# A change to a kernel

A Trainium2 kernel in raw Bass. Each change is traced through the code before it is run; then its result is given, and at the end why.

## The kernel

This version passes the check below.

~~~python
from contextlib import ExitStack
import concourse.bass as bass
from concourse import mybir
F32 = mybir.dt.float32
F32R = mybir.dt.float32r
F16 = mybir.dt.float16
I32 = mybir.dt.int32
U32 = mybir.dt.uint32
ALU = mybir.AluOpType
ACT = mybir.ActivationFunctionType
P = 128
QUAD = 32
ONE_HOT = (0, 2, 4, 6, 7, 8, 9)
def runs(fields):
    out, i = [], 0
    while i < len(fields):
        step = fields[i + 1] - fields[i] if i + 1 < len(fields) else 1
        n = 1
        while i + n < len(fields) and fields[i + n] - fields[i + n - 1] == step:
            n += 1
        out.append((i, fields[i], step, n))
        i += n
    return out
def dlrm_tower(nc, dense, ids, tables, w_top1, b_top1, w_top2, b_top2, w_top3, out):
    B, D = dense.shape
    F = ids.shape[1]
    N = F + 1
    T = B // P
    H1, H2 = w_top1.shape[1], w_top2.shape[1]
    O1, O2 = H1 // P, H2 // P
    M = N - 1
    CH = -(-M // (P // QUAD))
    NQ = P // QUAD
    assert D == P and B == T * P and N <= QUAD
    gathered = [f for f in range(F) if f not in ONE_HOT]
    groups = [gathered[i:i + 4] for i in range(0, len(gathered), 4)]
    NG = len(groups)
    S = len(ONE_HOT)
    TP = [max(p for p in range(1, P + 1) if tables[f].shape[0] % p == 0) for f in ONE_HOT]
    TC = [tables[f].shape[0] // p for f, p in zip(ONE_HOT, TP)]
    assert max(tables[f].shape[0] for f in ONE_HOT) <= 2048
    TPX, TCX = max(TP), max(TC)
    C1 = CH + 1
    BATCHES = ((0, T - 1), (T - 1, T))
    BW = max(b - a for a, b in BATCHES) * P
    HALF = P // 2
    SPAN = 8
    GANGS = P // (4 * SPAN)
    with ExitStack() as ctx:
        def sb(name, shape, dt):
            return ctx.enter_context(nc.sbuf_tensor(name, shape, dt))
        def ps(name, shape, dt):
            return ctx.enter_context(nc.psum_tensor(name, shape, dt))
        def sem(name):
            return ctx.enter_context(nc.semaphore(name))
        ids_i = sb("ids_i", [P, T, F], I32)
        ids_h = sb("ids_h", [P, T, F], F16)
        ident = sb("ident", [P, P], F32)
        ident_h = sb("ident_h", [P, P], F16)
        row_i = sb("row_i", [P, TCX], I32)
        row_of = {tc: sb(f"row_of{tc}", [P, tc], F32) for tc in sorted(set(TC))}
        row_of_i = {tc: sb(f"row_of_i{tc}", [P, tc], I32) for tc in sorted(set(TC))}
        dense_r = sb("dense_r", [P, T, D], F32)
        dense_t = sb("dense_t", [P, B], F32)
        dense_hi = sb("dense_hi", [P, BW], F32R)
        dense_lo = sb("dense_lo", [P, BW], F32R)
        rows = sb("rows", [P, 2, len(gathered), D], F32)
        table = sb("table", [TPX, 2, TCX, D], F32)
        table_hi = sb("table_hi", [TPX, 2, TCX, D], F32R)
        table_lo = sb("table_lo", [TPX, 2, TCX, D], F32R)
        ids_bc = sb("ids_bc", [P, 2, B], F32)
        one_hot = sb("one_hot", [P, 2, TCX, B], F32R)
        assert B == H1 and TCX == C1 and O2 == 2
        w1_hi, w1_lo = one_hot[:, 0], one_hot[:, 1]
        vecs_t = sb("vecs_t", [P, T, P, QUAD], F32)
        pairs = sb("pairs", [P, CH, P], F32)
        pairs_hi = sb("pairs_hi", [P, CH, BW], F32R)
        pairs_lo = sb("pairs_lo", [P, CH, BW], F32R)
        w1_pair = sb("w1_pair", [P, CH, H1], F32)
        w1_d = sb("w1_d", [P, 2, H1], F32)
        w2 = sb("w2", [P, O1, H2], F32)
        w3 = sb("w3", [P, O2], F32)
        b1 = sb("b1", [P, O1], F32)
        b2 = sb("b2", [P, O2], F32)
        h1 = sb("h1", [P, O1, BW], F32)
        h2 = ids_bc[:, :, 0:BW]
        y = sb("y", [1, P, T], F32)
        turned = [ps(f"turned{i}", [P, 4, P], F32) for i in range(2)]
        gram = [ps(f"gram{i}", [P, SPAN, P], F32) for i in range(2)]
        acc = [ps(f"acc{i}", [P, B], F32) for i in range(2)]
        ids_landed = sem("ids_landed")
        dense_landed = sem("dense_landed")
        table_landed = [sem(f"table_landed{s}") for s in range(S)]
        group_landed = [[sem(f"group_landed{t}_{j}") for j in range(NG)] for t in range(T)]
        w1_landed = sem("w1_landed")
        rest_landed = sem("rest_landed")
        ident_zero = sem("ident_zero")
        ident_ready = sem("ident_ready")
        iota_ready = sem("iota_ready")
        consts_ready = sem("consts_ready")
        pads_ready = sem("pads_ready")
        w1_zero = sem("w1_zero")
        w1_ready = sem("w1_ready")
        acc_ready = sem("acc_ready")
        acc_kept = sem("acc_kept")
        hi_ready = sem("hi_ready")
        lo_ready = sem("lo_ready")
        hot_ready = sem("hot_ready")
        turned_ready = sem("turned_ready")
        kept_act = sem("kept_act")
        kept_dve = sem("kept_dve")
        gram_ready = sem("gram_ready")
        moved_act = sem("moved_act")
        moved_dve = sem("moved_dve")
        pairs_hi_ready = sem("pairs_hi_ready")
        pairs_split = sem("pairs_split")
        w1_hi_ready = sem("w1_hi_ready")
        w1_lo_ready = sem("w1_lo_ready")
        dense_split = sem("dense_split")
        out_written = sem("out_written")
        uses = [("dense", None, None)] + [("hot", s, None) for s in range(S)]
        uses += [("group", t, j) for t in range(T) for j in range(NG)]
        number = {u: n for n, u in enumerate(uses)}
        by_act = [u[0] != "group" or n % 2 == 0 for n, u in enumerate(uses)]
        kept = {}
        for n, u in enumerate(uses):
            same = by_act[:n + 1].count(by_act[n])
            kept[n] = (kept_act if by_act[n] else kept_dve, same)
        acc_uses = [("ids", s, None) for s in range(S)]
        for a in range(len(BATCHES)):
            acc_uses += [("one", a, o) for o in range(O1)] + [("two", a, o) for o in range(O2)] + [("three", a, 0)]
        acc_number = {u: n for n, u in enumerate(acc_uses)}
        layers = [[u for u in acc_uses if u[1] == a and u[0] != "ids"] for a in range(len(BATCHES))]
        steps = [("turn", 0, j) for j in range(NG)]
        for t in range(T - 1):
            for k in range(max(GANGS, NG)):
                if k < GANGS:
                    steps.append(("gram", t, k))
                if t < T - 2 and k < NG:
                    steps.append(("turn", t + 1, k))
        early, late = layers[0][:-1], layers[0][-1:]
        for i, u in enumerate(early):
            steps.append(u)
            if i < NG - 1:
                steps.append(("turn", T - 1, i))
        steps.append(("turn", T - 1, NG - 1))
        steps += [("gram", T - 1, 0)] + late + [("gram", T - 1, k) for k in range(1, GANGS)] + layers[1]
        assert sorted(x for x in steps if x[0] == "turn") == [("turn", t, j) for t in range(T) for j in range(NG)]
        def vec_slots(t, n, step, count):
            v = vecs_t[:, t].rearrange("d b n -> d n b")
            return v[:, n:n + step * (count - 1) + 1:step, :]
        def gram_block(s, q, w, g):
            col = s * M + q * CH
            return gram[g % 2][QUAD * s:QUAD * s + QUAD, :, col:col + w].rearrange("n k c -> n c k")
        def pair_place(s, q, w, g):
            b = g % GANGS * SPAN * 4
            return pairs[QUAD * q:QUAD * q + QUAD, 0:w, b + s:b + 4 * SPAN:4]
        def w1_chunk(c):
            return w1_pair[:, c, :] if c < CH else w1_d[:, 0, :]
        block = ctx.enter_context(nc.Block())
        @block.sync
        def _(sp):
            sp.dma_start(ids_i[:], ids.rearrange("(p t) f -> p t f", t=T)).then_inc(ids_landed, 16)
            def load_table(s):
                src = tables[ONE_HOT[s]].rearrange("(p c) d -> p c d", c=TC[s])
                cut = TP[s] // 16 * 16
                if s >= 2:
                    sp.wait_ge(hi_ready, s - 1)
                    sp.wait_ge(lo_ready, s - 1)
                sp.dma_start(table[0:cut, s % 2, 0:TC[s], :], src[0:cut]).then_inc(table_landed[s], 16)
                sp.dma_start(table[cut:TP[s], s % 2, 0:TC[s], :], src[cut:TP[s]]).then_inc(table_landed[s], 16)
            def load_w1(m):
                q, c = divmod(m, CH)
                first = D + m * N - m * (m + 1) // 2
                sp.dma_start(w1_pair[QUAD * q + m + 1:QUAD * q + N, c, :],
                             w_top1[first:first + N - 1 - m, :]).then_inc(w1_landed, 16)
            load_table(0)
            sp.dma_start(dense_r[:], dense.rearrange("(p t) d -> p t d", t=T)).then_inc(dense_landed, 16)
            for s in range(1, 4):
                load_table(s)
            sp.wait_ge(w1_zero, 1)
            per = -(-M // (S - 4))
            for s in range(4, S):
                for m in range(per * (s - 4), min(M, per * (s - 3))):
                    load_w1(m)
                load_table(s)
            sp.dma_start(w1_d[:, 0, :], w_top1[0:D, :]).then_inc(w1_landed, 16)
            sp.dma_start(w1_d[:, 1, :], w_top1[w_top1.shape[0] - D:, :]).then_inc(w1_landed, 16)
            sp.dma_start(w2[:], w_top2.rearrange("(c p) n -> p c n", p=P)).then_inc(rest_landed, 16)
            with nc.allow_non_contiguous_dma(reason="biases and a column, one element per partition"):
                sp.dma_start(b1[:], b_top1.rearrange("(c p) -> p c", p=P)).then_inc(rest_landed, 16)
                sp.dma_start(b2[:], b_top2.rearrange("(c p) -> p c", p=P)).then_inc(rest_landed, 16)
                sp.dma_start(w3[:], w_top3.rearrange("(c p) o -> p (c o)", p=P)).then_inc(rest_landed, 16)
            sp.wait_ge(acc_kept, len(acc_uses))
            sp.dma_start(out.rearrange("(a b) o -> a (b o)", a=1),
                         y[:].rearrange("a p t -> a (p t)")).then_inc(out_written, 16)
            sp.wait_ge(out_written, 16)
        @block.gpsimd
        def _(pool):
            pool.memset(ident[:], 0.0).then_inc(ident_zero, 1)
            pool.wait_ge(ident_zero, 1)
            pool.affine_select(out=ident[:], in_=ident[:], compare_op=ALU.not_equal, fill=1.0, base=0,
                               pattern=[[-1, P]], channel_multiplier=1).then_inc(ident_ready, 1)
            for tc in sorted(row_of):
                pool.iota(row_of_i[tc][:], pattern=[[1, tc]], base=0, channel_multiplier=tc).then_inc(iota_ready, 1)
            pool.wait_ge(ids_landed, 16)
            at = {f: i for i, f in enumerate(gathered)}
            for t in range(T):
                for j, group in enumerate(groups):
                    if t >= 2:
                        pool.wait_ge(turned_ready, number["group", t - 2, j] + 1)
                    for f in group:
                        pool.indirect_dma_start(
                            rows[:, t % 2, at[f], :], None, tables[f],
                            bass.IndirectOffsetOnAxis(ap=ids_i[:, t, f:f + 1].bitcast(U32), axis=0),
                        ).then_inc(group_landed[t][j], 16)
        @block.vector
        def _(dve):
            dve.wait_ge(iota_ready, len(row_of))
            for tc in sorted(row_of):
                nc.vector.tensor_copy(row_of[tc][:], row_of_i[tc][:])
            dve.wait_ge(ident_ready, 1)
            nc.vector.tensor_copy(ident_h[:], ident[:])
            dve.wait_ge(ids_landed, 16)
            nc.vector.tensor_scalar(ids_h[:], ids_i[:], 2047.0, None, ALU.min).then_inc(consts_ready, 1)
            dve.wait_ge(consts_ready, 1)
            for s in range(S):
                dve.wait_ge(acc_kept, s + 1)
                if s >= 2:
                    dve.wait_ge(turned_ready, number["hot", s - 2, None] + 1)
                for c in range(TC[s]):
                    nc.vector.tensor_scalar(one_hot[0:TP[s], s % 2, c, :], ids_bc[0:TP[s], s % 2, :],
                                            row_of[TC[s]][0:TP[s], c:c + 1], None,
                                            ALU.is_equal).then_inc(hot_ready, 1)
                    if c == 3:
                        dve.wait_ge(hi_ready, s + 1)
                        nc.vector.tensor_tensor(table_lo[0:TP[s], s % 2, 0:TC[s], :],
                                                table[0:TP[s], s % 2, 0:TC[s], :],
                                                table_hi[0:TP[s], s % 2, 0:TC[s], :],
                                                ALU.subtract).then_inc(lo_ready, 1)
            dve.wait_ge(kept_act, 1)
            nc.vector.tensor_copy(dense_hi[:], dense_t[:, 0:BW]).then_inc(dense_split, 1)
            dve.wait_ge(dense_split, 1)
            nc.vector.tensor_tensor(dense_lo[:], dense_t[:, 0:BW], dense_hi[:], ALU.subtract).then_inc(dense_split, 1)
            def split_pairs(t, half):
                src = pairs[:, :, half * HALF:half * HALF + HALF]
                at = t * P + half * HALF
                hi, lo = pairs_hi[:, :, at:at + HALF], pairs_lo[:, :, at:at + HALF]
                dve.wait_ge(moved_act, GANGS * t + 2 * half + 2)
                dve.wait_ge(moved_dve, GANGS * t + 2 * half + 2)
                nc.vector.tensor_copy(hi, src).then_inc(pairs_hi_ready, 1)
                dve.wait_ge(pairs_hi_ready, 2 * t + half + 1)
                nc.vector.tensor_tensor(lo, src, hi, ALU.subtract).then_inc(pairs_split, 1)
            def turned_kept(t, j):
                n = number["group", t, j]
                if not by_act[n]:
                    dve.wait_ge(turned_ready, n + 1)
                    for at, f, step, count in runs(groups[j]):
                        last = nc.vector.tensor_copy(vec_slots(t, f + 1, step, count),
                                                     turned[n % 2][:, at:at + count, :])
                    last.then_inc(kept_dve, 1)
            def pairs_moved(t, k):
                g = GANGS * t + k
                dve.wait_ge(gram_ready, g + 1)
                if k == 0 and t:
                    dve.wait_ge(pairs_split, 2 * t)
                for s in (2, 3):
                    for q in range(NQ):
                        w = min(CH, M - CH * q)
                        last = nc.vector.tensor_copy(pair_place(s, q, w, g), gram_block(s, q, w, g))
                last.then_inc(moved_dve, 1)
                if k % 2 and t < T - 1:
                    split_pairs(t, k // 2)
                if g == 0:
                    dve.wait_ge(w1_landed, 16 * (M + 2))
                    nc.vector.tensor_tensor(w1_d[:, 0, :], w1_d[:, 0, :], w1_d[:, 1, :],
                                            ALU.add).then_inc(w1_ready, 1)
                c = g - 3
                if 0 <= c < C1:
                    dve.wait_ge(w1_hi_ready, c + 1)
                    nc.vector.tensor_tensor(w1_lo[:, c, :], w1_chunk(c), w1_hi[:, c, :],
                                            ALU.subtract).then_inc(w1_lo_ready, 1)
            for kind, a, i in steps:
                if kind == "turn":
                    turned_kept(a, i)
                elif kind == "gram":
                    pairs_moved(a, i)
        @block.scalar
        def _(act):
            def keep(n):
                kind, a, j = uses[n]
                act.wait_ge(turned_ready, n + 1)
                if kind == "dense":
                    for t in range(T):
                        nc.scalar.activation(vec_slots(t, 0, 1, 1), turned[n % 2][:, t:t + 1, :], ACT.Copy)
                    last = nc.scalar.activation(dense_t[:].rearrange("d (t b) -> d t b", t=T), turned[n % 2][:], ACT.Copy)
                elif kind == "hot":
                    v = vecs_t[:, :, :, ONE_HOT[a] + 1]
                    last = nc.scalar.activation(v, turned[n % 2][:], ACT.Copy)
                else:
                    for at, f, step, count in runs(groups[j]):
                        last = nc.scalar.activation(vec_slots(a, f + 1, step, count),
                                                    turned[n % 2][:, at:at + count, :], ACT.Copy)
                last.then_inc(kept_act, 1)
            def spread_kept(s):
                act.wait_ge(acc_ready, s + 1)
                if s >= 2:
                    act.wait_ge(hot_ready, sum(TC[:s - 1]))
                nc.scalar.activation(ids_bc[:, s % 2, :], acc[s % 2][:], ACT.Copy).then_inc(acc_kept, 1)
            def table_high(s):
                act.wait_ge(table_landed[s], 32)
                if s >= 2:
                    act.wait_ge(turned_ready, number["hot", s - 2, None] + 1)
                nc.scalar.activation(table_hi[0:TP[s], s % 2, 0:TC[s], :], table[0:TP[s], s % 2, 0:TC[s], :],
                                     ACT.Copy).then_inc(hi_ready, 1)
            spread_kept(0)
            table_high(0)
            keep(0)
            spread_kept(1)
            table_high(1)
            act.wait_ge(ident_ready, 1)
            for c in range(CH):
                last = nc.scalar.activation(w1_pair[:, c, :].rearrange("p (a b) -> p a b", b=P),
                                            ident[:].rearrange("p (a b) -> p a b", a=1).to_broadcast([P, H1 // P, P]),
                                            ACT.Copy, scale=0.0)
            last.then_inc(w1_zero, 1)
            for s in range(1, S):
                keep(number["hot", s - 1, None])
                if s + 1 < S:
                    spread_kept(s + 1)
                    table_high(s + 1)
                if s == 1:
                    for t in range(T):
                        nc.scalar.activation(vecs_t[:, t, :, N:QUAD], ident[:].rearrange("p (a b) -> p b a", a=1).to_broadcast([P, P, QUAD - N]),
                                             ACT.Copy, scale=0.0)
                    last = nc.scalar.activation(pairs[P - QUAD:P, M - CH * (NQ - 1):CH, :],
                                                ident[P - QUAD:P, :].rearrange("p (a b) -> p a b", a=1).to_broadcast([QUAD, NQ * CH - M, P]),
                                                ACT.Copy, scale=0.0)
                    last.then_inc(pads_ready, 1)
            keep(number["hot", S - 1, None])
            def layer_kept(kind, batch, o):
                n = acc_number[kind, batch, o]
                first, end = BATCHES[batch]
                w = (end - first) * P
                act.wait_ge(acc_ready, n + 1)
                if kind == "one":
                    last = nc.scalar.activation(h1[:, o, 0:w], acc[n % 2][:, 0:w], ACT.Relu, bias=b1[:, o:o + 1])
                elif kind == "two":
                    last = nc.scalar.activation(h2[:, o, 0:w], acc[n % 2][:, 0:w], ACT.Relu, bias=b2[:, o:o + 1])
                else:
                    last = nc.scalar.activation(y[0:1, :, first:end],
                                                acc[n % 2][0:1, 0:w].rearrange("a (t p) -> a p t", p=P), ACT.Copy)
                last.then_inc(acc_kept, 1)
            act.wait_ge(rest_landed, 64)
            def pairs_moved(t, k):
                g = GANGS * t + k
                act.wait_ge(gram_ready, g + 1)
                if k == 0 and t:
                    act.wait_ge(pairs_split, 2 * t)
                for s in (0, 1):
                    for q in range(NQ):
                        w = min(CH, M - CH * q)
                        last = nc.scalar.activation(pair_place(s, q, w, g), gram_block(s, q, w, g), ACT.Copy)
                last.then_inc(moved_act, 1)
                if g == 0:
                    act.wait_ge(turned_ready, number["hot", S - 1, None] + 1)
                    act.wait_ge(w1_landed, 16 * (M + 2))
                if g < C1:
                    if g == CH:
                        act.wait_ge(w1_ready, 1)
                    nc.scalar.activation(w1_hi[:, g, :], w1_chunk(g), ACT.Copy).then_inc(w1_hi_ready, 1)
            for kind, a, i in steps:
                if kind == "turn":
                    if by_act[number["group", a, i]]:
                        keep(number["group", a, i])
                elif kind == "gram":
                    pairs_moved(a, i)
                else:
                    layer_kept(kind, a, i)
        @block.tensor
        def _(pe):
            def bank_free(n):
                if n >= 2:
                    pe.wait_ge(*kept[n - 2])
            def spread_ids(s):
                if s >= 2:
                    pe.wait_ge(acc_kept, s - 1)
                for t in range(T):
                    col = ids_h[:, t, ONE_HOT[s]:ONE_HOT[s] + 1]
                    last = nc.tensor.matmul(acc[s % 2][:, t * P:t * P + P], col.to_broadcast([P, P]), ident_h[:],
                                            start=True, stop=True)
                last.then_inc(acc_ready, 1)
            pe.wait_ge(consts_ready, 1)
            spread_ids(0)
            pe.wait_ge(ident_ready, 1)
            pe.wait_ge(dense_landed, 16)
            for t in range(T):
                last = nc.tensor.transpose(turned[0][:, t, :], dense_r[:, t, :], ident[:])
            last.then_inc(turned_ready, 1)
            def layer(kind, batch, o):
                n = acc_number[kind, batch, o]
                first, end = BATCHES[batch]
                w = (end - first) * P
                oc = slice(o * P, o * P + P)
                pe.wait_ge(acc_kept, n - 1)
                if kind == "one":
                    if batch == 0 and o == 0:
                        pe.wait_ge(pairs_split, 2 * end)
                        pe.wait_ge(w1_lo_ready, C1)
                        pe.wait_ge(dense_split, 2)
                    if batch == 1 and o == 0:
                        pe.wait_ge(moved_act, GANGS * T)
                        pe.wait_ge(moved_dve, GANGS * T)
                    for c in range(C1):
                        if batch == 1:
                            x = pairs[:, c, :] if c < CH else dense_t[:, first * P:end * P]
                            last = nc.tensor.matmul(acc[n % 2][:, 0:w], w1_chunk(c)[:, oc], x,
                                                    start=(c == 0), stop=(c == C1 - 1))
                            continue
                        if c < CH:
                            x_hi, x_lo = pairs_hi[:, c, :], pairs_lo[:, c, :]
                        else:
                            x_hi, x_lo = dense_hi[:], dense_lo[:]
                        nc.tensor.matmul(acc[n % 2][:, 0:w], w1_hi[:, c, oc], x_hi, start=(c == 0), stop=False)
                        nc.tensor.matmul(acc[n % 2][:, 0:w], w1_hi[:, c, oc], x_lo, start=False, stop=False)
                        last = nc.tensor.matmul(acc[n % 2][:, 0:w], w1_lo[:, c, oc], x_hi,
                                                start=False, stop=(c == C1 - 1))
                elif kind == "two":
                    if o == 0:
                        pe.wait_ge(acc_kept, n)
                    for c in range(O1):
                        last = nc.tensor.matmul(acc[n % 2][:, 0:w], w2[:, c, oc], h1[:, c, 0:w],
                                                start=(c == 0), stop=(c == O1 - 1))
                else:
                    pe.wait_ge(acc_kept, n)
                    for c in range(O2):
                        last = nc.tensor.matmul(acc[n % 2][0:1, 0:w], w3[:, c:c + 1], h2[:, c, 0:w],
                                                start=(c == 0), stop=(c == O2 - 1))
                last.then_inc(acc_ready, 1)
            for s in range(S):
                if s + 1 < S:
                    spread_ids(s + 1)
                n = number["hot", s, None]
                bank_free(n)
                for part in (table_hi, table_lo):
                    for c in range(TC[s]):
                        if part is table_hi:
                            pe.wait_ge(hot_ready, sum(TC[:s]) + c + 1)
                        if c == 0:
                            pe.wait_ge(hi_ready if part is table_hi else lo_ready, s + 1)
                        last = nc.tensor.matmul(turned[n % 2][:], part[0:TP[s], s % 2, c, :],
                                                one_hot[0:TP[s], s % 2, c, :],
                                                start=(c == 0 and part is table_hi),
                                                stop=(c == TC[s] - 1 and part is table_lo))
                last.then_inc(turned_ready, 1)
            at = {f: i for i, f in enumerate(gathered)}
            def turn(t, j):
                n = number["group", t, j]
                bank_free(n)
                pe.wait_ge(group_landed[t][j], 16 * len(groups[j]))
                for i, f in enumerate(groups[j]):
                    last = nc.tensor.transpose(turned[n % 2][:, i, :], rows[:, t % 2, at[f], :], ident[:])
                last.then_inc(turned_ready, 1)
            def gram_products(t, k):
                g = GANGS * t + k
                if k == 0:
                    n = number["group", t, NG - 1]
                    pe.wait_ge(*kept[n])
                    pe.wait_ge(*kept[n - 1])
                if g == 0:
                    pe.wait_ge(kept_act, S + 1)
                    pe.wait_ge(pads_ready, 1)
                if g >= 2:
                    pe.wait_ge(moved_act, g - 1)
                    pe.wait_ge(moved_dve, g - 1)
                for i in range(SPAN):
                    first = (k * SPAN + i) * 4
                    four = vecs_t[:, t, first:first + 4, :]
                    last = nc.tensor.matmul(gram[g % 2][:, i, 0:4 * M].rearrange("n (s m) -> n s m", m=M),
                                            four.rearrange("d s n -> d (s n)"), four[:, :, 0:M],
                                            start=True, stop=True)
                last.then_inc(gram_ready, 1)
            pe.wait_ge(rest_landed, 64)
            for kind, a, i in steps:
                if kind == "turn":
                    turn(a, i)
                elif kind == "gram":
                    gram_products(a, i)
                else:
                    layer(kind, a, i)
def kernel(**inputs):
    import numpy as _np
    import concourse.bacc as _bacc
    from concourse import mybir as _mybir
    from concourse.bass_utils import run_bass_kernel_spmd as _run
    nc = _bacc.Bacc("TRN2", target_bir_lowering=False, num_devices=1)
    arrays, aps = {}, {}
    for name, value in inputs.items():
        a = _np.ascontiguousarray(value)
        arrays[f"in_{name}"] = a
        aps[name] = nc.dram_tensor(f"in_{name}", a.shape, _mybir.dt.from_np(a.dtype), kind="ExternalInput").ap()
    batch, fields = arrays["in_ids"].shape
    out = nc.dram_tensor("out_y", (batch, 1), _mybir.dt.float32, kind="ExternalOutput").ap()
    dlrm_tower(nc, aps["r_dense_features"], aps["ids"], [aps[f"tbl_{f}"] for f in range(fields)],
               aps["W_top1"], aps["b_top1"], aps["W_top2"], aps["b_top2"], aps["W_top3"], out)
    r = _run(nc, [arrays], core_ids=[0])
    return r.results[0]["out_y"]
~~~

## The check

Each version is built for the chip and then run in the instruction-level simulator with its race detector on. The run must end, and the outputs must be finite and agree with the reference within bounds. A version can fail by a data race, a semaphore race, a deadlock, NaN or inf, wrong values, a read of memory that it has not written, or a refusal by the build. The simulator fills memory that was never written with NaN and refuses most reads of bytes that still belong to an earlier tile. The race detector takes semaphore waits and drains, with what follows from them, as order. Queue order serves between TensorE's matmuls and transposes, except in the row-tile case below; on another engine it does not order a compute instruction's write after an earlier compute instruction's read, whatever the distance. It also counts as data races, when nothing orders them, two engines on one PSUM bank and 32-partition quadrant, reads included; two matmuls from different row tiles of one tiling mode into one bank and quadrant; and two Pool instructions in which different Q7 cores both read or both write the same 16 partitions, the cores being counted from each operand's start partition. A wait on an engine's compute instruction covers its earlier compute instructions. Most reads of SBUF or PSUM bytes last written under another tensor's name are refused, padding included.

## Change 1, to the kernel above

~~~diff
--- before.py
+++ after.py
@@ -83,6 +83,7 @@
         b1 = sb("b1", [P, O1], F32)
         b2 = sb("b2", [P, O2], F32)
         h1 = sb("h1", [P, O1, BW], F32)
+        square = h1[:].rearrange("p o b -> p (o b)")[:, 0:B]
         h2 = ids_bc[:, :, 0:BW]
         y = sb("y", [1, P, T], F32)
         turned = [ps(f"turned{i}", [P, 4, P], F32) for i in range(2)]
@@ -106,6 +107,8 @@
         hi_ready = sem("hi_ready")
         lo_ready = sem("lo_ready")
         hot_ready = sem("hot_ready")
+        hot_square = sem("hot_square")
+        hot_ready_act = sem("hot_ready_act")
         turned_ready = sem("turned_ready")
         kept_act = sem("kept_act")
         kept_dve = sem("kept_dve")
@@ -131,20 +134,24 @@
             acc_uses += [("one", a, o) for o in range(O1)] + [("two", a, o) for o in range(O2)] + [("three", a, 0)]
         acc_number = {u: n for n, u in enumerate(acc_uses)}
         layers = [[u for u in acc_uses if u[1] == a and u[0] != "ids"] for a in range(len(BATCHES))]
+        turns_after = {k: [j for j in range(NG) if min(GANGS - 2, j * (GANGS - 1) // NG) == k] for k in range(GANGS)}
         steps = [("turn", 0, j) for j in range(NG)]
+        splits = []
         for t in range(T - 1):
-            for k in range(max(GANGS, NG)):
-                if k < GANGS:
-                    steps.append(("gram", t, k))
-                if t < T - 2 and k < NG:
-                    steps.append(("turn", t + 1, k))
-        early, late = layers[0][:-1], layers[0][-1:]
-        for i, u in enumerate(early):
-            steps.append(u)
-            if i < NG - 1:
-                steps.append(("turn", T - 1, i))
-        steps.append(("turn", T - 1, NG - 1))
-        steps += [("gram", T - 1, 0)] + late + [("gram", T - 1, k) for k in range(1, GANGS)] + layers[1]
+            for k in range(GANGS):
+                steps.append(("gram", t, k))
+                if t < T - 2:
+                    steps += [("turn", t + 1, j) for j in turns_after[k]]
+                steps += splits
+                g = GANGS * t + k
+                splits = [("split", t, k // 2)] if k % 2 else []
+                if 0 <= g - 2 < C1:
+                    splits.append(("weights", g - 2, None))
+        steps += splits + [("turn", T - 1, 0)]
+        for j, u in zip(range(1, NG), layers[0]):
+            steps += [u, ("turn", T - 1, j)]
+        steps += layers[0][NG - 1:-1] + [("gram", T - 1, 0), layers[0][-1]]
+        steps += [("gram", T - 1, k) for k in range(1, GANGS)] + layers[1]
         assert sorted(x for x in steps if x[0] == "turn") == [("turn", t, j) for t in range(T) for j in range(NG)]
         def vec_slots(t, n, step, count):
             v = vecs_t[:, t].rearrange("d b n -> d n b")
@@ -155,6 +162,8 @@
         def pair_place(s, q, w, g):
             b = g % GANGS * SPAN * 4
             return pairs[QUAD * q:QUAD * q + QUAD, 0:w, b + s:b + 4 * SPAN:4]
+        def hot_by_dve(s):
+            return sum(TC[:s]) - s
         def w1_chunk(c):
             return w1_pair[:, c, :] if c < CH else w1_d[:, 0, :]
         block = ctx.enter_context(nc.Block())
@@ -228,7 +237,7 @@
                 dve.wait_ge(acc_kept, s + 1)
                 if s >= 2:
                     dve.wait_ge(turned_ready, number["hot", s - 2, None] + 1)
-                for c in range(TC[s]):
+                for c in range(TC[s] - 1):
                     nc.vector.tensor_scalar(one_hot[0:TP[s], s % 2, c, :], ids_bc[0:TP[s], s % 2, :],
                                             row_of[TC[s]][0:TP[s], c:c + 1], None,
                                             ALU.is_equal).then_inc(hot_ready, 1)
@@ -262,29 +271,30 @@
             def pairs_moved(t, k):
                 g = GANGS * t + k
                 dve.wait_ge(gram_ready, g + 1)
-                if k == 0 and t:
-                    dve.wait_ge(pairs_split, 2 * t)
+                if k % 2 == 0 and t:
+                    dve.wait_ge(pairs_split, 2 * (t - 1) + k // 2 + 1)
                 for s in (2, 3):
                     for q in range(NQ):
                         w = min(CH, M - CH * q)
                         last = nc.vector.tensor_copy(pair_place(s, q, w, g), gram_block(s, q, w, g))
                 last.then_inc(moved_dve, 1)
-                if k % 2 and t < T - 1:
-                    split_pairs(t, k // 2)
                 if g == 0:
                     dve.wait_ge(w1_landed, 16 * (M + 2))
                     nc.vector.tensor_tensor(w1_d[:, 0, :], w1_d[:, 0, :], w1_d[:, 1, :],
                                             ALU.add).then_inc(w1_ready, 1)
-                c = g - 3
-                if 0 <= c < C1:
-                    dve.wait_ge(w1_hi_ready, c + 1)
-                    nc.vector.tensor_tensor(w1_lo[:, c, :], w1_chunk(c), w1_hi[:, c, :],
-                                            ALU.subtract).then_inc(w1_lo_ready, 1)
+            def split_weights(c):
+                dve.wait_ge(w1_hi_ready, c + 1)
+                nc.vector.tensor_tensor(w1_lo[:, c, :], w1_chunk(c), w1_hi[:, c, :],
+                                        ALU.subtract).then_inc(w1_lo_ready, 1)
             for kind, a, i in steps:
                 if kind == "turn":
                     turned_kept(a, i)
                 elif kind == "gram":
                     pairs_moved(a, i)
+                elif kind == "split":
+                    split_pairs(a, i)
+                elif kind == "weights":
+                    split_weights(a)
         @block.scalar
         def _(act):
             def keep(n):
@@ -305,8 +315,22 @@
             def spread_kept(s):
                 act.wait_ge(acc_ready, s + 1)
                 if s >= 2:
-                    act.wait_ge(hot_ready, sum(TC[:s - 1]))
+                    act.wait_ge(hot_ready, hot_by_dve(s - 1))
                 nc.scalar.activation(ids_bc[:, s % 2, :], acc[s % 2][:], ACT.Copy).then_inc(acc_kept, 1)
+            def hot_last(s):
+                c = TC[s] - 1
+                act.wait_ge(acc_kept, s + 1)
+                if s == 0:
+                    act.wait_ge(consts_ready, 1)
+                if s >= 2:
+                    act.wait_ge(turned_ready, number["hot", s - 2, None] + 1)
+                if s:
+                    act.wait_ge(hot_ready_act, s)
+                nc.scalar.activation(square[0:TP[s], :], ids_bc[0:TP[s], s % 2, :], ACT.Square, scale=-1.0,
+                                     bias=row_of[TC[s]][0:TP[s], c:c + 1]).then_inc(hot_square, 1)
+                act.wait_ge(hot_square, s + 1)
+                nc.scalar.activation(one_hot[0:TP[s], s % 2, c, :], square[0:TP[s], :], ACT.Relu,
+                                     scale=-1.0, bias=1.0).then_inc(hot_ready_act, 1)
             def table_high(s):
                 act.wait_ge(table_landed[s], 32)
                 if s >= 2:
@@ -315,9 +339,11 @@
                                      ACT.Copy).then_inc(hi_ready, 1)
             spread_kept(0)
             table_high(0)
+            hot_last(0)
             keep(0)
             spread_kept(1)
             table_high(1)
+            hot_last(1)
             act.wait_ge(ident_ready, 1)
             for c in range(CH):
                 last = nc.scalar.activation(w1_pair[:, c, :].rearrange("p (a b) -> p a b", b=P),
@@ -329,6 +355,7 @@
                 if s + 1 < S:
                     spread_kept(s + 1)
                     table_high(s + 1)
+                    hot_last(s + 1)
                 if s == 1:
                     for t in range(T):
                         nc.scalar.activation(vecs_t[:, t, :, N:QUAD], ident[:].rearrange("p (a b) -> p b a", a=1).to_broadcast([P, P, QUAD - N]),
@@ -355,8 +382,8 @@
             def pairs_moved(t, k):
                 g = GANGS * t + k
                 act.wait_ge(gram_ready, g + 1)
-                if k == 0 and t:
-                    act.wait_ge(pairs_split, 2 * t)
+                if k % 2 == 0 and t:
+                    act.wait_ge(pairs_split, 2 * (t - 1) + k // 2 + 1)
                 for s in (0, 1):
                     for q in range(NQ):
                         w = min(CH, M - CH * q)
@@ -375,7 +402,7 @@
                         keep(number["group", a, i])
                 elif kind == "gram":
                     pairs_moved(a, i)
-                else:
+                elif kind in ("one", "two", "three"):
                     layer_kept(kind, a, i)
         @block.tensor
         def _(pe):
@@ -404,27 +431,27 @@
                 oc = slice(o * P, o * P + P)
                 pe.wait_ge(acc_kept, n - 1)
                 if kind == "one":
-                    if batch == 0 and o == 0:
-                        pe.wait_ge(pairs_split, 2 * end)
-                        pe.wait_ge(w1_lo_ready, C1)
-                        pe.wait_ge(dense_split, 2)
-                    if batch == 1 and o == 0:
-                        pe.wait_ge(moved_act, GANGS * T)
-                        pe.wait_ge(moved_dve, GANGS * T)
-                    for c in range(C1):
+                    for c in (CH, *range(CH)):
+                        if o == 0 and batch == 0 and c == CH:
+                            pe.wait_ge(w1_lo_ready, C1)
+                            pe.wait_ge(dense_split, 2)
+                        if o == 0 and batch == 0 and c == 0:
+                            pe.wait_ge(pairs_split, 2 * end)
+                        if o == 0 and batch == 1 and c == 0:
+                            pe.wait_ge(moved_act, GANGS * T)
+                            pe.wait_ge(moved_dve, GANGS * T)
+                        begin, done = c == CH, c == CH - 1
                         if batch == 1:
                             x = pairs[:, c, :] if c < CH else dense_t[:, first * P:end * P]
-                            last = nc.tensor.matmul(acc[n % 2][:, 0:w], w1_chunk(c)[:, oc], x,
-                                                    start=(c == 0), stop=(c == C1 - 1))
+                            last = nc.tensor.matmul(acc[n % 2][:, 0:w], w1_chunk(c)[:, oc], x, start=begin, stop=done)
                             continue
                         if c < CH:
                             x_hi, x_lo = pairs_hi[:, c, :], pairs_lo[:, c, :]
                         else:
                             x_hi, x_lo = dense_hi[:], dense_lo[:]
-                        nc.tensor.matmul(acc[n % 2][:, 0:w], w1_hi[:, c, oc], x_hi, start=(c == 0), stop=False)
+                        nc.tensor.matmul(acc[n % 2][:, 0:w], w1_hi[:, c, oc], x_hi, start=begin, stop=False)
                         nc.tensor.matmul(acc[n % 2][:, 0:w], w1_hi[:, c, oc], x_lo, start=False, stop=False)
-                        last = nc.tensor.matmul(acc[n % 2][:, 0:w], w1_lo[:, c, oc], x_hi,
-                                                start=False, stop=(c == C1 - 1))
+                        last = nc.tensor.matmul(acc[n % 2][:, 0:w], w1_lo[:, c, oc], x_hi, start=False, stop=done)
                 elif kind == "two":
                     if o == 0:
                         pe.wait_ge(acc_kept, n)
@@ -444,8 +471,10 @@
                 bank_free(n)
                 for part in (table_hi, table_lo):
                     for c in range(TC[s]):
-                        if part is table_hi:
-                            pe.wait_ge(hot_ready, sum(TC[:s]) + c + 1)
+                        if part is table_hi and c < TC[s] - 1:
+                            pe.wait_ge(hot_ready, hot_by_dve(s) + c + 1)
+                        elif part is table_hi:
+                            pe.wait_ge(hot_ready_act, s + 1)
                         if c == 0:
                             pe.wait_ge(hi_ready if part is table_hi else lo_ready, s + 1)
                         last = nc.tensor.matmul(turned[n % 2][:], part[0:TP[s], s % 2, c, :],
@@ -486,7 +515,7 @@
                     turn(a, i)
                 elif kind == "gram":
                     gram_products(a, i)
-                else:
+                elif kind in ("one", "two", "three"):
                     layer(kind, a, i)
 def kernel(**inputs):
     import numpy as _np
~~~

### Trace

1. The hunks in order.
   - `square`, a view of the first B columns of `h1`.
   - Semaphores `hot_square` and `hot_ready_act`.
   - `steps` rebuilt with `turns_after`, and "split" and "weights" entries.
   - `hot_by_dve`.
   - The DVE one-hot loop ends at `TC[s] - 1`.
   - DVE `pairs_moved` waits on half splits; `split_weights` is moved out.
   - `spread_kept` threshold; new `hot_last` on ACT with its three call sites.
   - ACT `pairs_moved` wait; ACT filter on layer kinds.
   - PE layer "one" takes chunk CH first; PE hot waits are divided; PE filter.

2. Shapes. `turned` holds 4 blocks of P columns and dense writes T of them. `assert B == H1 and TCX == C1 and O2 == 2` fixes the rest. Table sizes and F are not printed. As a worked case take T=4, B=512, F=26: M=26, CH=7, C1=8, 19 gathered fields, NG=5, GANGS=4, O1=4, BW=384. `h1` flattens to 1536 columns, so `[:, 0:B]` is in bounds and adds no bytes.

3. `steps`. `j * 3 // 5` gives 0,0,1,1,2, so turns 0,1 follow k=0, turns 2,3 follow k=1, and turn 4 follows k=2. All five are emitted for t+1 = 1 and 2. The last batch emits turn 0, then one0, turn1, one1, turn2, one2, turn3, one3, turn4, then `layers[0][4:-1]` = two0, two1, then gram(3,0) and three. Nothing is lost or repeated.

4. Deferred entries. After gram g, the list built at g-1 is appended. Split(0,0), built at g=1, runs after gram 2; split(0,1), built at g=3, runs after gram 4. Weights c=0 is built at g=2 and runs after gram 3; c=7 is built at g=9 and runs after gram 10. Split(2,1), built at g=11, is flushed by `steps += splits`. That makes six splits and eight weights, matching `2 * end` = 6 and `C1` = 8.

5. Could a gram overwrite pairs still being split? Gram k writes columns 32k to 32k+31, so half 0 belongs to k=0,1 and half 1 to k=2,3. Gram(1,0) waits `pairs_split` for 1, which is split(0,0); gram(1,2) waits for 2, which is split(0,1). Gram(1,0) may run beside split(0,1), but the columns are 0-31 against 64-127. At t=3 the waits are 5 and 6. Both ACT and DVE carry them, so a DVE write after its own earlier read is also covered.

6. Could these waits cycle? DVE reaches gram(1,0) with split(0,0) already in its queue. It reaches gram(1,2) after split(0,1), which follows gram(1,0). Split(0,1) needs `moved_act` 4, and ACT supplies that at gram 3. ACT gram(1,2) needs split(0,1), which needs only moves through gram 3. No cycle.

7. Weights. `split_weights(c)` waits `w1_hi_ready` c+1, and ACT posts that at gram c. For c=7 ACT first waits `w1_ready`, posted by DVE at g=0. The write into `one_hot[:, 1]` follows ACT's g=0 wait for the last hot use, hence PE's reads and both writers of that buffer.

8. Layer "one". The order is CH, 0, ..., CH-1. `begin` is true only at CH and `done` only at CH-1, the last visited. The Trainium skill's PSUM page says the first matmul of a group clears the written bits and the rest add; that holds. Batch 0 waits `w1_lo_ready` 8 and `dense_split` 2 before chunk CH, and `pairs_split` 6 before chunk 0. Batch 1 reads `dense_t` and `w1_d` first. `dense_t` is covered by PE's earlier `kept_act` S+1, and `w1_d` by the `w1_lo_ready` chain. Its pairs reads wait for 16 moves on both engines.

9. The one-hot counts. DVE posts TC-1 per table, so `hot_by_dve(s)` is `sum(TC[:s]) - s`. With TC=8 that is 0, 7, 14, ..., 42. PE at s=1, c=6 waits for 14, exactly DVE's last for that table; c=7 waits `hot_ready_act` 2. `spread_kept(2)` waits for 7, meaning DVE's reads of `ids_bc[:, 0]` for table 0 are finished.

10. Does ACT's own read of `ids_bc` race the next spread? `hot_last(0)` waits `hot_square` 1 before its second activation, so spread 2 comes after that read completed. Reuse of `square` waits `hot_ready_act` s. The read of `square` waits `hot_square` s+1. The fresh `ids_bc` is read after `acc_kept` s+1, and `row_of` after `consts_ready`, whose wait covers the earlier DVE copies. Closed on each edge.

11. `one_hot` slot reuse. ACT waits `turned_ready` for use s-2, and PE had waited for both writers before that. DVE waits the same. Within one table the c indices are disjoint. Later `h1` writes come after `acc_ready` of layer one, behind PE's waits on `hot_ready_act`.

12. Deadlock among hot uses? ACT runs `hot_last(0)` and `hot_last(1)` before the loop. In the loop, `keep(hot s-1)` needs PE hot s-1, whose `hot_last` has been issued. PE issues `spread_ids(s+1)` before hot s, so spread_kept(s+1) is fed. No cycle.

13. Values. `Square` of row minus id is 0 at a match and at least 1 otherwise; `Relu(1 - square)` gives 1 or 0. The largest difference, 2047, squares to about 4.19 million, below 2^24. The output is F32R, as the DVE one was. The operands are SBUF with [TP,1] or constant bias. A constant bias of 1.0 with Relu is new here; the ScalarE page allows immediate bias, but the builder's handling is not printed.

14. `if c == 3` still guards `table_lo`, and the loop now reaches c = TC-2. A table with TC of 4 would lose `lo_ready` and stop PE. With TC=8 c=3 is reached. The sizes are not printed; the old code needed at least 4 and the new one needs 5, so only a table of exactly 4 breaks. The maximum is C1. A residual risk, not a finding.

15. Weighing up: no race, count or order fault is found. The riskiest new access is the reuse of `square` and `ids_bc` by ACT, closed by `act.wait_ge(hot_square, s + 1)` and `act.wait_ge(hot_ready_act, s)`. The remaining doubts are an unprinted table with TC of 4 and the constant bias. The forecast is a pass.

Verdict before the run: it passes the check (chance of passing: 84 in 100).

### Result

The version passed the check.

## Why change 1 passed

A near version deadlocked:

~~~text
DeadlockException: Deadlock detected!
simulate(): machine quiescent with 26 timeline(s) still parked — deadlock:
  core 0 I-112: parked on SemWait { wait: SyncWait { sync_type: semaphore, id: 139, ant_name: Some("acc_kept"), wait_mode: sem_ge_imm, wait_value: Some(21), wait_reg: None }, receive_overhead_ns: 0 }
  core 0 I-1352: parked on SemWait { wait: SyncWait { sync_type: semaphore, id: 146, ant_name: Some("kept_act"), wait_mode: sem_ge_imm, wait_value: Some(14), wait_reg: None }, receive_overhead_ns: 12 }
[cut]
~~~

From that version to this one:

~~~diff
--- before.py
+++ after.py
@@ -272,6 +272,6 @@
                 g = GANGS * t + k
                 dve.wait_ge(gram_ready, g + 1)
-                if k == 0 and t:
-                    dve.wait_ge(pairs_split, 2 * t)
+                if k % 2 == 0 and t:
+                    dve.wait_ge(pairs_split, 2 * (t - 1) + k // 2 + 1)
                 for s in (2, 3):
                     for q in range(NQ):
@@ -383,6 +383,6 @@
                 g = GANGS * t + k
                 act.wait_ge(gram_ready, g + 1)
-                if k == 0 and t:
-                    act.wait_ge(pairs_split, 2 * t)
+                if k % 2 == 0 and t:
+                    act.wait_ge(pairs_split, 2 * (t - 1) + k // 2 + 1)
                 for s in (0, 1):
                     for q in range(NQ):
~~~

It holds because each gram waits only for the half of `pairs` that it overwrites, by `dve.wait_ge(pairs_split, 2 * (t - 1) + k // 2 + 1)` and the same wait on ACT. The new `steps` list puts each split but the last one gram later: split(0,0) after gram(0,2), and split(0,1) after gram(1,0). At gram(1,0) the wait asks for 1, which split(0,0) has already supplied. At gram(1,2) it asks for 2, and split(0,1) stands before it in DVE's stream.

The near version asked for `2 * t` = 2 at gram(1,0). The second increment comes from split(0,1), which DVE issues only after gram(1,0), so DVE waits for its own later instruction. ACT parks on the same value.

The message fits. `acc_kept` 21 is likely SP's wait before the output store: 7 + 14 uses. `kept_act` 14 is likely PE's `bank_free` for turn(2,2). With NG = 5 that is use 20 waiting for use 18, turn(2,0), which ACT copies only after gram(1,0). The parked DVE and ACT entries are cut. The deciding rule comes from the code: an engine's stream cannot pass a wait whose increment it issues later. The near version on a chip: not run.

The trace in hindsight. The forecast was right. Step 6 decided it, resting on the placement counted in step 4 and the thresholds 1, 2, 5 and 6 in step 5. It placed split(0,1) after gram(1,0) and before gram(1,2), which is the very edge that the near version breaks. 

The worked case in step 2 was a guess at unprinted sizes. The message's 21 confirms four layer-one blocks, hence B = 512 and T = 4, and its `kept_act` 14 agrees with NG = 5. Step 9 used a guessed TC of 8 for every table.

The pass settles two open doubts: the build accepts the constant bias of step 13, and the tested tables do not meet the case of exactly 4 columns in step 14.

To carry over. When an engine's work is deferred past a later step of its own stream, recount every wait on that work's semaphore: where that engine alone raises it, the threshold of its own wait must be reachable from increments issued before the wait. Here, waiting per half of the buffer, not for both halves, kept it reachable.
